# Masked graph attention network with residuals and layer normalisation over sixteen graphs

A Trainium2 kernel in raw Bass, and a series of changes to it. Each change is traced through the code, then its result is given.

For each of 16 graphs of 512 nodes the kernel runs two single-head attention layers, then an eight-head layer, each with a residual and a layer norm. A prologue, a steady loop and a tail walk over score tiles: PE forms scores, transposes and products, ACT takes the exponentials and the high parts of split operands, and DVE does the masks, low parts and, with ACT, the PSUM evacuations. Pool applies the gains and shifts of the layer norms and splits operands into high and low halves, while the SP queue moves data. Three `ps_j` banks carry the jobs that fill the gaps between tiles, and `y_f`, `y_l`, `x0`, `x1` and `x2` are reused from graph to graph. Counted semaphores order the engines, and dependent instructions on one engine too.

## The inputs

The reference program's inputs, by name, type and shape:

~~~text
x: float32 [16, 512, 256]
adj: int32 [16, 512, 512]
L0_gnn_Wq: float32 [2, 128, 256]
L0_gnn_bq: float32 [2, 128]
L0_gnn_Wk: float32 [2, 128, 256]
L0_gnn_bk: float32 [2, 128]
L0_gnn_Wc: float32 [2, 256, 256]
L0_gnn_ln_g: float32 [2, 256]
L0_gnn_ln_b: float32 [2, 256]
L1_gnn_Wq: float32 [256, 256]
L1_gnn_bq: float32 [256]
L1_gnn_Wk: float32 [256, 256]
L1_gnn_bk: float32 [256]
L1_gnn_Wv: float32 [256, 256]
L1_gnn_bv: float32 [256]
L1_gnn_Wo: float32 [256, 256]
L1_gnn_bo: float32 [256]
L1_gnn_gamma: float32 [256]
L1_gnn_beta: float32 [256]
~~~

## The kernel

This version passes the check below. Parts that the changes do not touch are left out, as marked.

~~~python
from contextlib import ExitStack
import concourse.bass as bass
from concourse import mybir
P = 128
NB, N, D = 16, 512, 256
F = 128
H, HD = 8, 32
NT = N // P
DC = D // P
LN_EPS = 1e-5
L0_SCALE = float(F) ** -0.5 / 256
L1_SCALE = float(HD) ** -0.5 / 256
MASKED = -1e33
UP = 16.0
NONE_LEFT = 1e28
SUM_FLOOR = 0.5
LOOP_SLOTS = [("H", 3, "i"), ("H", 4, "i"), ("H", 5, "i"), ("L", 0, "i+2"), ("H", 6, "i"), ("H", 7, "i"),
              ("H", 0, "i+1"), ("H", 1, "i+1"), ("H", 2, "i+1"), ("L", 1, "i+2")]
LOOPS = NB - 2
LOOP_TILES = len(LOOP_SLOTS) * NT
TAIL_SLOTS = [("H", h, "i") for h in range(3, 8)] + [("H", h, "i+1") for h in range(8)]
AHEAD = 4
PT_RING = 5
MASKS = 3
SBANKS = 3
LOOP_JOBS = [
    ("AV", (1, 2), "i+1", 1, (None, None, 0, 1)),
    ("N", None, "i+1", 1, (4,)),
    ("OG", (1, 0), "i", 0, (3, 5, 7)),
    ("R", None, "i", 0, (3,)),
    ("QK", (0, 2), "i+2", 0, (2, 4)),
    ("XW", (2, 0), "i+2", 0, (8, 10)),
    ("QH", (1, 2), "i+1", 0, (12, 13)),
    ("AV", (0, 1), "i+2", 0, (14, 15, 16, 17)),
    ("V", (0, 2), "i+1", 0, (18, 37)),
    ("QH", (2, 0), "i+1", 1, (19, 21)),
    ("N", None, "i+2", 0, (18,)),
    ("R", None, "i", 1, (22,)),
    ("OG", (1, 2), "i", 1, (22, 24, 26)),
    ("QK", (0, 2), "i+2", 1, (27, 28)),
    ("M", None, "i+3", 0, (33,)),
    ("M", None, "i+3", 1, (34,)),
    ("XW", (1, 0), "i+2", 1, (30, 35)),
    ("WO", (0, 2), "i", 0, (32, 34)),
    ("AV", (1, 2), "i+2", 1, (38, 39, None, None)),
]
PRO_BLOCKS = [
    (3, [("L", 0, 0), ("L", 0, 1)],
     [("X", (0, 1), 0, 0), ("S", None, 0, 0), ("QK", (2, 0), 0, 0), ("XW", (1, 2), 0, 0)],
     [("D", None, 0, 0, (1,)),
      ("QK", (0, 1), 1, 0, (0, 0)),
      ("M", None, 1, 0, (0,)),
      ("M", None, 1, 1, (0,)),
      ("AV", (2, 0), 0, 0, (2, 2, 3, 3)),
      ("N", None, 0, 0, (3,)),
      ("XW", (1, 2), 1, 0, (3, 4)),
      ("W", None, 0, 1, (3, 3, 7)),
      ("X", (0, 1), 0, 1, (5, 5)),
      ("B", (2,), 0, 0, (5,)),
      ("QK", (0, 1), 0, 1, (6, 6)),
      ("W", None, 0, 2, (7, None)),
      ("AV", (2, 0), 1, 0, (7, None, None, None))]),
    (3, [("L", 1, 0)],
     [],
     [("AV", (2, 0), 1, 0, (None, 0, 1, 2)),
      ("N", None, 1, 0, (3,)),
      ("XW", (1, 2), 0, 1, (2, 3)),
      ("Z", (0,), 0, 0, (3,)),
      ("AV", (1, 2), 0, 1, (3, 3, 3, 3))]),
    (3, [("L", 1, 1)],
     [("QK", (0, 1), 1, 1), ("N", None, 0, 1), ("W", None, 0, 2, (1,)), ("XW", (2, 0), 1, 1)],
     [("X", (1, 2), 0, 2, (0, 0)),
      ("QH", (0, 1), 0, 0, (1, 1)),
      ("QH", (2, 0), 0, 1, (2, 3)),
      ("V", (1, 2), 0, 0, (3, 3)),
      ("AV", (1, 2), 1, 1, (3, 3, None, None))]),
    (4, [("H", 0, 0), ("H", 1, 0), ("H", 2, 0)],
     [],
     [("M", None, 2, 0, (3,)),
      ("M", None, 2, 1, (5,)),
      ("U", (0,), 0, 0, (4,)),
      ("C", (0,), 0, 0, (6,))]),
]
TAIL_JOBS = [
    ("AV", (1, 2), "i+1", 1, (None, None, 0, 0)),
    ("R", None, "i", 0, (3,)),
    ("N", None, "i+1", 1, (1,)),
# ... lines 88 to 90 left out
    ("OG", (0, 1), "i", 1, (19, 21, 24)),
    ("R", None, "i", 1, (19,)),
    ("V", (2, 1), "i+1", 0, (25, 31)),
    ("WO", (0, 1), "i", 0, (27, 29)),
    ("R", None, "i+1", 0, (34,)),
    ("OG", (2, 0), "i+1", 0, (35, 37, 40)),
    ("R", None, "i+1", 1, (51,)),
    ("OG", (1, 2), "i+1", 1, (51, 51, 51)),
    ("WO", (0, 1), "i+1", 0, (51, 51)),
]
PRO_TILES = NT * sum(len(slots) for _, slots, _, _ in PRO_BLOCKS)
PROMPT = {("QK", 1, 0, 0), ("QK", 1, 0, 1), ("W", 0, 1, 0), ("AV", 0, 0, 2), ("AV", 0, 0, 3), ("X", 0, 1, 0),
          ("X", 0, 1, 1), ("QK", 0, 1, 0), ("QK", 0, 1, 1), ("AV", 1, 0, 2), ("AV", 1, 0, 3), ("X", 0, 2, 0),
          ("X", 0, 2, 1), ("QH", 0, 0, 0), ("QH", 0, 0, 1)}
PARTS = {"AV": 4, "OG": 3, "R": 1, "N": 1, "S": 1, "B": 1, "Z": 1, "U": 1, "C": 1, "D": 1, "M": 1}
PRO_SLOTS = sum(len(slots) for _, slots, _, _ in PRO_BLOCKS)
LOOP_COPIES = [(), (3,), (3,), (), (3,), (), (1, 3), (3,), (), ()]
PRO_COPIES, TAIL_COPIES = [(3,)] * (PRO_SLOTS - 3) + [(1, 3)] * 3, [(3,)] * 5 + [(1, 3)] * 8
DVE_COPIES = PRO_COPIES + LOOP_COPIES * LOOPS + TAIL_COPIES
def graph_attention(nc, x, adj, l0, l1, out):
    fp32, fp16, bf16, i32 = mybir.dt.float32, mybir.dt.float16, mybir.dt.bfloat16, mybir.dt.int32
    ALU, ACT = mybir.AluOpType, mybir.ActivationFunctionType
    ALONG = mybir.AxisListType.X
    x_v = x.rearrange("b (t p) d -> b p t d", p=P)
    adj_v = adj.rearrange("b (t p) k -> b p t k", p=P)
    out_v = out.rearrange("b (t p) d -> b p t d", p=P)
    ctx = ExitStack()
    with ctx:
        def sb(name, shape, dt=fp32):
            return ctx.enter_context(nc.sbuf_tensor(name, shape, dt))
        def sem(name):
            return ctx.enter_context(nc.semaphore(name))
# ... lines 123 to 194 left out
        ps_s = [ctx.enter_context(nc.psum_tensor(f"ps_s{n}", [P, N], fp32)) for n in range(SBANKS)]
        ps_t = [ctx.enter_context(nc.psum_tensor(f"ps_t{n}", [P, NT, P], fp32)) for n in range(2)]
        ps_j = [ctx.enter_context(nc.psum_tensor(f"ps_j{n}", [P, N], fp32)) for n in range(3)]
        bounce = nc.dram_tensor("bounce", [DC, 4, HD, 4, N], fp16).ap()
# ... lines 199 to 229 left out
        wo_up, wo_hi, wo_ready = sem("wo_up"), sem("wo_hi"), sem("wo_ready")
        y_ready = {s: sem(f"y_ready_{s}") for s in "LF"}
        stats_ready = {s: sem(f"stats_ready_{s}") for s in "LF"}
        aggregated = {s: sem(f"aggregated_{s}") for s in "LF"}
        moments_ready = {s: sem(f"moments_ready_{s}") for s in "LF"}
        rstd_ready = {s: sem(f"rstd_ready_{s}") for s in "LF"}
        normed = {s: sem(f"normed_{s}") for s in "LF"}
        gained = {s: sem(f"gained_{s}") for s in "LF"}
        ln_done = {s: sem(f"ln_done_{s}") for s in "LF"}
        xres_ready, out_stored = sem("xres_ready"), sem("out_stored")
        last_rows, last_stored = sem("last_rows"), sem("last_stored")
        floors_in = sem("floors_in")
        waits_passed = sem("waits_passed")
        FIRST = 2
        N_WEIGHTS0_IN = 3
        N_WEIGHTS1_IN = 2 + 3 + 3
        N_BIASES0_IN = 2
        N_BIASES_IN = 3
        N_WEIGHTS_IN = 2 + 2 * 3
        def slots_before(i):
            return sum(len(slots) for _, slots, _, _ in PRO_BLOCKS) + len(LOOP_SLOTS) * i
        def nth(b, l):
            if isinstance(b, int) and b + l == 1:
                return 2 if l else 1
            return 2 * b + l
        def l_buffer(b, l):
            return 1 if isinstance(b, int) and (b, l) == (1, 0) else l
        def sums_buffer(b, l):
            return b if early(b, 2) else l
        def y_of(b, l):
            return y_turn if isinstance(b, int) and (b, l) == (1, 0) else y_l
        def q_and_k(b, l):
            if isinstance(b, int) and (b, l) == (1, 0):
                return xt2[:, 0], xt2[:, 1]
            return qt0[:], kt0[:]
        def by_dve(q, r):
            return r in DVE_COPIES[q]
        def copied(q, r):
            mine = [t for t in range(NT) if by_dve(q, t) == by_dve(q, r)]
            by_dve_before = sum(map(len, DVE_COPIES[:q]))
            before = by_dve_before if by_dve(q, r) else NT * q - by_dve_before
            return copied_dve if by_dve(q, r) else copied_act, before + mine.index(r) + 1
        def pt_of(b, n):
            return pt_h[:, (H * b + n) % PT_RING]
        def scores_bank(pos):
            return pos % SBANKS if pos < LOOP_TILES - 1 else 1
        def scores_since(pos):
            return next(d for d in range(1, LOOP_TILES) if scores_bank((pos - d) % LOOP_TILES) == scores_bank(pos))
        def dma_turn(b, l):
            return (None, 1)[b] + l if b < 2 else nth(b, l) - 1
        def wait_xt(eng, b, l):
            if b == 0:
                eng.wait_ge(x_lo, 2 * (l + 1))
            else:
                eng.wait_ge(xt_in, 16 * dma_turn(b, l))
        def wait_xt2(eng, b):
            if b == 0:
                eng.wait_ge(x_lo, 6)
            else:
                eng.wait_ge(xt2_in, 16 * b)
        def x_parts(l, half):
            return [xt2[:, a, half] if l == 2 else xt[:, l_buffer(0, l), a, half] for a in range(2)]
        def x_tile(b):
            return x2 if isinstance(b, int) and b == 1 else x0
        def x_loaded(b):
            if early(b, 2):
                return (x_in, 16) if b == 0 else (x1_in, 16)
            return x_in, 16 * b
        def adj_tile(b, h):
            return (adj_next if b == 1 else adj_t)[:, 2 * h:2 * h + 2]
        def adj_loaded(b, h):
            return (adj1_in, 32) if b == 1 else (adj_in[h], 16 * max(b, 1))
        def in_pairs(b):
            return b < NB - 1
        def early(count, n):
            return isinstance(count, int) and count < n
        def settle(eng):
            eng.sem_inc(waits_passed, 1)
        def program(walk):
# ... lines 309 to 317 left out
            def named(rows, i):
                graph_of = {"i": i, "i+1": i + 1, "i+2": i + 2, "i+3": i + 3}
                rows = [tuple(graph_of.get(v, v) if isinstance(v, str) else v for v in row) for row in rows]
                return [row for row in rows if NB not in row[2:3]]
            def before_loop_body(i):
                if i == 0:
                    return from_prologue
                return {bank: occupants for bank, occupants in block(0, (), jobs=named(LOOP_JOBS, i - 1)).in_bank.items()}
# ... lines 326 to 331 left out
        class block:
            def __init__(self, q0, slots, pre=(), jobs=(), last=(), before=False, after=None, at=0, ahead=AHEAD, prev=None):
                self.q0, self.slots, self.before, self.after, self.at = q0, slots, before, after, at
                self.n, self.ahead, self.prev = len(slots) * NT, ahead, prev
# ... lines 336 to 357 left out
            def tile(self, k):
                s, r = k // NT, k % NT
                if s < 0:
                    return None if self.prev is None else (self.q0 + s, r, *self.prev, None)
                pos = (self.at + k) % LOOP_TILES
                if s < len(self.slots):
                    return (self.q0 + s, r, *self.slots[s], pos)
                return None if self.after is None else (self.q0 + s, r, *self.after, pos)
            def tiles_at(self, k, ahead):
                first = not self.before and k == 0
                ks = range(0 if first else k + ahead, k + ahead + 1)
                return [t for t in map(self.tile, ks) if t is not None]
            def slot_of(self, kind, n, b):
                for s, (kind_, n_, b_) in enumerate(self.slots):
                    same_graph = b is b_ or (isinstance(b, int) and isinstance(b_, int) and b == b_)
                    if (kind_, n_) == (kind, n) and same_graph:
                        return self.q0 + s
                return self.q0 - 1
            def late_jobs(self, k):
                def prompt(j):
                    return (j[0], *j[2:5]) in PROMPT
                got = [j for j in self.jobs.get(k - 1, ()) if not prompt(j)]
                return got + [j for j in self.jobs.get(k, ()) if k >= self.n - 1 or prompt(j)]
        PART_PAIRS = ((0, 0), (0, 1), (1, 0))
# ... lines 382 to 393 left out
        def _(sp):
            def load_adj(b, h):
                if not early(b, 2):
                    sp.wait_ge(mask_ready, 2 * (0 if early(b, 3) else b - 1) + h + 1)
                    settle(sp)
                sp.dma_start(adj_tile(b, h), adj_v[b][:, 2 * h:2 * h + 2]).then_inc(adj_loaded(b, h)[0], 16)
            def load_raw(name, src, done_in):
                sp.dma_start(raw[name].rearrange("p (c e) -> p c e", c=DC),
                             src.rearrange("(c p) e -> p c e", p=P)).then_inc(done_in, 16)
            def load_layer(l, done_in):
                for name, src, width in (("wq0", l0["Wq"], F), ("wk0", l0["Wk"], F), ("wc0", l0["Wc"], D)):
                    sp.dma_start(raw[name][:, l * DC * width:(l + 1) * DC * width].rearrange("p (c f) -> p c f", c=DC),
                                 src[l].rearrange("(c p) f -> p c f", p=P)).then_inc(done_in, 16)
            def load_x(b):
                if not early(b, 2):
                    sp.wait_ge(y_ready["L"], 2 * nth(0 if early(b, 3) else b - 1, 0) + 2)
                    settle(sp)
                sp.dma_start(x_tile(b)[:], x_v[b]).then_inc(x_loaded(b)[0], 16)
            def turn_x(b, l):
                L = nth(b, l)
# ... lines 414 to 418 left out
                if early(b, 2) and l == 1:
                    sp.wait_ge(done["XW"], 2 * L)
                    settle(sp)
                elif not early(b, 2):
                    sp.wait_ge(done["XW"], 2 * (L - 1))
                    settle(sp)
                if dma_turn(b, l) > 1:
# ... lines 426 to 510 left out
            for t in range(NT):
                sp.wait_ge(last_rows, t + 1)
                sp.dma_start(out_v[NB - 1][:, t], y_f[:, t]).then_inc(last_stored, 16)
            sp.wait_ge(last_stored, 16 * NT)
        @blk.gpsimd
        def _(pool):
            pool.memset(ident[:], 1.0).then_inc(ident_zero, 1)
            pool.memset(minus_half[:], -0.5).then_inc(half_in, 1)
            pool.memset(sum_l[:, :, :, 1:2], SUM_FLOOR).then_inc(floors_in, 1)
            pool.memset(zero[:], 0.0).then_inc(floors_in, 1)
            pool.memset(sum_l[:, :, :, 2:3], 1.0).then_inc(floors_in, 1)
            for s in "LF":
                pool.memset(moments[s][:, :, 2:3], LN_EPS).then_inc(floors_in, 1)
            pool.wait_ge(ident_zero, 1)
            pool.affine_select(out=ident[:], in_=ident[:], compare_op=ALU.is_equal, fill=0.0, base=0,
                               pattern=[[-1, P]], channel_multiplier=1).then_inc(ident_in, 1)
            def rstd_of(s, c):
                pool.wait_ge(moments_ready[s], c + 1)
                pool.tensor_tensor(rstd[s][:], var_eps[s][:], minus_half[:], ALU.pow).then_inc(rstd_ready[s], 1)
            def gain_and_shift(s, c, y, norm, dst):
                g = gain[:, norm:norm + 1, :].to_broadcast([P, NT, D])
                h = shift[:, norm:norm + 1, :].to_broadcast([P, NT, D])
                pool.tensor_tensor(dst[:], y[:], g, ALU.mult).then_inc(gained[s], 1)
                pool.wait_ge(gained[s], c + 1)
                if norm == 1 and early(c, 3):
                    pool.wait_ge(shift_ready, 1)
                pool.tensor_tensor(dst[:], dst[:], h, ALU.add).then_inc(shifted if norm == 0 else ln_done[s], 1)
            def split(src, dst, high, ready, n):
                src = src[:].rearrange("p t (c k) -> p c t k", c=DC)
                pool.tensor_copy(dst[:, 0], src).then_inc(high, 1)
                if ready is not None:
                    pool.wait_ge(high, n + 1)
                    pool.tensor_tensor(dst[:, 1], src, dst[:, 0], ALU.subtract).then_inc(ready, 1)
            def split_x(b):
                pool.wait_ge(*x_loaded(b))
                settle(pool)
                if not early(b, 2):
                    pool.wait_ge(xt_in, 16 * dma_turn(b - 1, 0))
                    settle(pool)
                split(x_tile(b), xs, xs_hi, xs_ready, b - 1)
            def split_y(b, l):
                rstd_of("L", nth(b, l))
                pool.wait_ge(normed["L"], nth(b, l) + 1)
                settle(pool)
                if b == 0:
                    return
                if b > 1:
                    pool.wait_ge(xt2_in, 16 * (b - 1))
                    settle(pool)
                if l == 1:
                    pool.wait_ge(xt_in, 16 * dma_turn(b, 1))
                    settle(pool)
                split(y_of(b, l), ys, ys_hi, ys_ready, dma_turn(b, l) - 1)
            def add_bx(b, dst):
                if early(b, 1):
                    pool.wait_ge(bias_ready, 1)
                    settle(pool)
                pool.wait_ge(shifted, b + 1)
                spread = (y_f if early(b, 2) else y_l)[:]
                for t in range(NT):
                    last = pool.tensor_scalar(spread[:, t], bx1[:], zero[:], has_l[:, b % 2, t:t + 1], ALU.add, ALU.mult)
                last.then_inc(bx_spread, 1)
                pool.wait_ge(bx_spread, b + 1)
                last = pool.tensor_tensor(dst[:], dst[:], spread, ALU.add)
                last.then_inc(ln_done["L"], 1)
            def layer_norm_l0(b, l, dst):
                split_y(b, l)
                gain_and_shift("L", nth(b, l), y_l, l, dst)
            def split_wo():
                pool.tensor_scalar(wo1[:], wo1[:], UP, None, ALU.mult).then_inc(wo_up, 1)
                pool.wait_ge(wo_up, 1)
                pool.tensor_copy(wo_h[:, 0], wo1[:]).then_inc(wo_hi, 1)
                pool.wait_ge(wo_hi, 1)
                pool.tensor_tensor(wo_h[:, 1], wo1[:], wo_h[:, 0], ALU.subtract).then_inc(wo_ready, 1)
            def split_o(b, g):
                pool.wait_ge(ot_ready, FIRST + 2 * b + g + 1)
                settle(pool)
                if not early(b, 1):
                    pool.wait_ge(done["WO"], 2 * b)
                    settle(pool)
                pool.tensor_copy(ot_h[:, 0, g], ot[:, g]).then_inc(ot_hi, 1)
                pool.wait_ge(ot_hi, 2 * b + g + 1)
                pool.tensor_tensor(ot_h[:, 1, g], ot[:, g], ot_h[:, 0, g], ALU.subtract).then_inc(ot_lo, 1)
            def residual(b):
                pool.wait_ge(ln_done["L"], 2 * NB if isinstance(b, int) and b == NB - 1 else 2 * b + 3)
                settle(pool)
                pool.tensor_copy(y_f[:], x2[:]).then_inc(xres_ready, 1)
            def finish(b):
                rstd_of("F", b)
# ... lines 600 to 603 left out
                                              rstd["F"][:, t:t + 1], ALU.add, ALU.mult)
                last.then_inc(normed["F"], 1)
                pool.wait_ge(normed["F"], b + 1)
                gain_and_shift("F", b, y_f, 2, y_f)
                pool.wait_ge(ln_done["F"], b + 1)
                pool.dma_start(out_v[b], y_f[:]).then_inc(out_stored, 16)
                pool.wait_ge(out_stored, 16 * (b + 1))
            split_x(1)
            pool.wait_ge(weights_in, 16 * N_WEIGHTS_IN)
            split_wo()
            pool.tensor_tensor(shift[:, 1], shift[:, 1], bo1, ALU.add).then_inc(bo_added, 1)
            pool.wait_ge(bo_added, 1)
            layer_norm_l0(0, 0, x1)
            add_bx(0, x1)
            split_y(1, 0)
            split_y(0, 1)
            pool.wait_ge(weights_ready, 3)
            pool.tensor_tensor(y_f[:], y_turn, gain[:, 0:1, :].to_broadcast([P, NT, D]), ALU.mult)\
                .then_inc(gained["L"], 1)
            pool.wait_ge(y_ready["L"], 2 * nth(0, 1) + 2)
            settle(pool)
            pool.wait_ge(gained["L"], nth(1, 0) + 1)
            pool.tensor_tensor(x1[:], y_f[:], shift[:, 0:1, :].to_broadcast([P, NT, D]), ALU.add)\
                .then_inc(shifted, 1)
            add_bx(1, x1)
            pool.tensor_tensor(x2[:], y_l[:], gain[:, 1:2, :].to_broadcast([P, NT, D]), ALU.mult)\
                .then_inc(gained["L"], 1)
            split_x(2)
            pool.wait_ge(gained["L"], nth(0, 1) + 1)
            pool.wait_ge(shift_ready, 1)
            pool.tensor_tensor(x2[:], x2[:], shift[:, 1:2, :].to_broadcast([P, NT, D]), ALU.add)\
                .then_inc(ln_done["L"], 1)
            for i in range(LOOPS - 1):
                residual(i)
                layer_norm_l0(i + 1, 1, x2)
                split_o(i, 0)
                layer_norm_l0(i + 2, 0, x1)
                split_o(i, 1)
                split_x(i + 3)
                add_bx(i + 2, x1)
                finish(i)
            residual(LOOPS - 1)
# ... lines 646 to 659 left out
        def _(pe):
            def bank(index, occupants):
                for name, b, l, half in occupants:
                    if name == "B":
                        pe.wait_ge(bias_ready, 1)
                    if name == "Z":
                        pe.wait_ge(head_bias_ready, 1)
                    if name == "U":
                        pe.wait_ge(bv_ready, 1)
                    if name == "X":
                        pe.wait_ge(x_lo, 2 * l + half + 1)
                    if name == "C":
                        pe.wait_ge(shift_ready, 1)
                    if name == "QK":
                        pe.wait_ge(qk_ready, 2 * nth(b, l) + half + 1)
                    if name == "XW":
                        pe.wait_ge(xw_ready, 2 * nth(b, l) + half + 1)
                    if name == "AV":
                        pe.wait_ge(y_ready["L"], 2 * nth(b, l) + half + 1)
                    if name == "QH":
                        pe.wait_ge(lo_ready["QK"[half]], DC * b + l + 1)
                    if name == "V":
                        pe.wait_ge(v_ready, 2 * b + half + 1)
                    if name == "OG":
                        pe.wait_ge(rb_ready if half else ot_ready, FIRST + 2 * b + l + 1)
                    if name == "WO":
                        pe.wait_ge(y_ready["F"], FIRST + 2 * b + half + 1)
                return ps_j[index]
            def scores(q, r, kind, n, b, pos):
# ... lines 689 to 693 left out
                if kind == "L":
                    if r == 0:
                        pe.wait_ge(qk_ready, 2 * nth(b, n) + 2)
                    q_t, k_t = q_and_k(b, n)
                    for n_, (a, c) in enumerate(PART_PAIRS):
# ... lines 699 to 706 left out
            def split_product(dst, lhs, rhs, chunks=DC, more=False):
                terms = [(a, c, e) for e in range(chunks) for a, c in PART_PAIRS]
                for n, (a, c, e) in enumerate(terms):
                    last = pe.matmul(dst, lhs(a, e), rhs(c, e), start=n == 0,
                                     stop=n == len(terms) - 1 and not more)
                return last
            def transposes(q, r, kind, n, b, pos, before_last):
                pe.wait_ge(exps, NT * q + r + 1)
                if before_last is not None and before_last[2] == "L":
                    r_, l, b_ = before_last[1], before_last[3], before_last[4]
                    pe.wait_ge(pt_lo_ready, NT * nth(b_, l) + r_ + 1)
                if not early(NT * q + r, 2):
                    pe.wait_ge(*(copied(q, r - 2) if r >= 2 else copied(q - 1, r + 2)))
                for t in range(NT):
                    last = pe.transpose(ps_t[r % 2][:, t], probs[:, r, t * P:(t + 1) * P], ident[:])
                last.then_inc(transposed, 1)
            def job(name, banks, b, l, half, before, blk_):
                L = nth(b, l)
                def shift_through(sums, n, w, c0, shift_n):
                    for c in range(DC):
                        last = pe.matmul(sums[:, n:n + 1], w(c)[:, c0:c0 + P],
                                         shift_c[:, shift_n, c:c + 1], start=c == 0, stop=c == DC - 1)
                    return last
                if name == "X":
                    if half == 0:
                        if l == 0:
                            pe.wait_ge(x_in, 16)
                        else:
                            pe.wait_ge(normed["L"], nth(0, l - 1) + 1)
                    out_bank = bank(banks[half], before)
                    for t in range(NT):
# ... lines 738 to 774 left out
                if name == "QK":
# ... lines 776 to 778 left out
                    if early(b, 2) and l == 1 and half == 0:
                        pe.wait_ge(weights_ready, 1)
                    out_bank = bank(banks[half], before)
                    w = (wq0, wk0)[half]
                    last = split_product(out_bank[:], lambda a, c: w[:, a, l, c], lambda a, c: xt[:, l_buffer(b, l), a, c])
                    last.then_inc(done["QK"], 1)
                if name == "AV":
                    r = half
                    pe.wait_ge(pt_lo_ready, NT * L + r + 1)
                    if r == 0:
                        pe.wait_ge(xw_ready, 2 * L + 2)
                    out_bank = bank(banks[r // 2], before if r % 2 == 0 else ())
                    at = (r % 2) * D
                    last = split_product(out_bank[:, at:at + D], lambda a, t: pt_l[:, a, t, r * P:(r + 1) * P],
                                         lambda a, t: xw[:, a, t], NT)
                    last.then_inc(done["AV"], 1)
                if name == "XW":
                    wait_xt(pe, b, l)
                    out_bank = bank(banks[half], before)
                    if early(L, 1):
                        pe.wait_ge(weights0_ready, 3)
                    if early(b, 1) and l == 1:
                        pe.wait_ge(weights_ready, 2)
                    for t in range(2):
                        at = (2 * half + t) * P
                        last = split_product(out_bank[:, t * D:(t + 1) * D], lambda a, c: xt[:, l_buffer(b, l), a, c, at:at + P],
                                             lambda a, c: wc0[:, a, l, c])
                    last.then_inc(done["XW"], 1)
                if name == "QH":
                    wait_xt2(pe, b)
                    if early(b, 1) and half == 0:
                        pe.wait_ge(weights_in, 16 * N_WEIGHTS_IN)
                        pe.wait_ge(weights_ready, 3)
                    out_bank = bank(banks[half], before)
                    w = (wq1, wk1)[half]
                    last = split_product(out_bank[:], lambda a, c: w[:, a, c, l * P:(l + 1) * P],
                                         lambda a, c: xt2[:, a, c])
                    last.then_inc(done["QK"[half]], 1)
                if name == "V":
                    wait_xt2(pe, b)
                    out_bank = bank(banks[half], before)
                    for t in range(2):
                        at = (2 * half + t) * P
                        last = split_product(out_bank[:, t * D:(t + 1) * D],
                                             lambda a, c: xt2[:, a, c, at:at + P], lambda a, c: wv1[:, a, c])
# ... lines 824 to 864 left out
            def walk(b_):
                for j in b_.pre:
                    job(*j, b_)
                for k in range(b_.n):
# ... lines 869 to 873 left out
                    transposes(*b_.tile(k), b_.tile(k - 2))
# ... lines 875 to 882 left out
        def _(act):
            def exp(q, r, kind, n, b, pos):
                tile = NT * q + r
                act.wait_ge(masked, tile + 1)
                if not early(tile, 4):
                    act.wait_ge(transposed, tile - 3)
                nm, total = (nm_l, sum_l[:, :, :, 0]) if kind == "L" else (nm_h, sum_h)
                n = sums_buffer(b, n) if kind == "L" else n
                act.activation(probs[:, r], masked_s[:, r], ACT.Exp, bias=nm[:, n, r:r + 1], scale=-1.0,
                               accum_out=total[:, n, r:r + 1]).then_inc(exps, 1)
            def copy_tile(q, r, kind, n, b, pos):
                act.wait_ge(transposed, NT * q + r + 1)
                dst = (pt_l[:, 0] if kind == "L" else pt_of(b, n))[:, :, r * P:(r + 1) * P]
                act.activation(dst, ps_t[r % 2][:], ACT.Copy).then_inc(copied_act, 1)
            def job(name, banks, b, l, half, before, blk_):
                L = nth(b, l)
                if name == "S":
                    act.wait_ge(weights0_in, 16 * N_WEIGHTS0_IN)
                    for full, part, _ in split_weights[0]:
                        act.activation(part(0), full, ACT.Copy, scale=UP).then_inc(weights_hi, 1)
                    act.wait_ge(bias0_ready, 1)
                if name == "W" and half == 0:
                    act.wait_ge(scaled, 1)
                    for full, part, width in split_weights[l]:
                        for c in range(DC):
                            at = slice(c * width, (c + 1) * width)
                            act.activation(part(0)[:, at], full[:, at], ACT.Copy, scale=gain_up[:, l - 1, c:c + 1])\
                                .then_inc(weights_hi, 1)
                if name == "R":
                    act.wait_ge(r_h_ready, 2 * b + l + 1)
# ... lines 913 to 922 left out
                if name == "QK":
                    act.wait_ge(done["QK"], 2 * L + half + 1)
                    dst, bias = q_and_k(b, l)[half], (bq0, bk0)[half]
                    if early(b, 1) and l == 1:
                        act.wait_ge(bias_ready, 1)
                    act.activation(dst[:, 0], bank, ACT.Identity, bias=bias[:, l:l + 1]).then_inc(qk_hi, 1)
                if name == "XW":
                    act.wait_ge(done["XW"], 2 * L + half + 1)
                    act.activation(xw[:, 0, 2 * half:2 * half + 2].rearrange("p t e -> p (t e)"), bank, ACT.Copy,
                                   scale=1 / UP)\
# ... lines 933 to 937 left out
                if name == "QH":
                    act.wait_ge(done["QK"[half]], DC * b + l + 1)
                    if not early(b, 1):
                        act.wait_ge(bounced[half][l], 16 * b)
# ... lines 942 to 944 left out
                    act.activation(parts[:, l, 2 * half], bank, ACT.Identity, bias=bias[:, l:l + 1])\
                        .then_inc(hi_ready["QK"[half]], 1)
                if name == "OG" and half == 2:
                    g = l
# ... lines 949 to 951 left out
            def walk(b_):
                for j in b_.pre:
                    job(*j, b_)
                for k in range(b_.n):
                    for t in b_.tiles_at(k, b_.ahead - 2):
                        exp(*t)
                    copy_now(b_, k)
                    for j in b_.late_jobs(k):
                        job(*j, b_)
            def copy_now(b_, k):
                t = b_.tile(k)
                if not by_dve(*t[:2]):
                    copy_tile(*t)
# ... lines 965 to 967 left out
        def _(dve):
# ... lines 969 to 984 left out
            def copy_tile(q, r, kind, n, b, pos):
                dve.wait_ge(transposed, NT * q + r + 1)
                dst = (pt_l[:, 0] if kind == "L" else pt_of(b, n))[:, :, r * P:(r + 1) * P]
                dve.tensor_copy(dst, ps_t[r % 2][:]).then_inc(copied_dve, 1)
            def low_tile(q, r, kind, n, b, pos):
                dve.wait_ge(transposed, NT * q + r + 1)
                dve.wait_ge(*copied(q, r))
                at = slice(r * P, (r + 1) * P)
                low_part(pt_l[:, 1, :, at], ps_t[r % 2][:], pt_l[:, 0, :, at], pt_lo_ready)
            def statistics(s, c, y, half):
# ... lines 995 to 998 left out
                if half == 1:
# ... lines 1000 to 1006 left out
                    dve.tensor_reduce(var_eps[s][:], moments[s][:, :, 1:3], ALONG, ALU.add)\
                        .then_inc(moments_ready[s], 1)
            def low_part(dst, full, high, ready):
                dve.tensor_tensor(dst, full, high, ALU.subtract).then_inc(ready, 1)
            def low_weights(n, which=range(3)):
                for m, (full, part, width) in enumerate(split_weights[n]):
                    if m not in which:
                        continue
                    if n == 0:
                        dve.wait_ge(weights_hi, m + 1)
                        last = dve.scalar_tensor_tensor(part(1), full, UP, part(0), ALU.mult, ALU.subtract)
                        last.then_inc(weights0_ready, 1)
                    else:
                        for c in range(DC):
                            at = slice(c * width, (c + 1) * width)
                            dve.wait_ge(weights_hi, 3 + (3 * (n - 1) + m) * DC + c + 1)
                            last = dve.scalar_tensor_tensor(part(1)[:, at], full[:, at], gain_up[:, n - 1, c:c + 1],
                                                            part(0)[:, at], ALU.mult, ALU.subtract)
                if n:
                    last.then_inc(weights_ready, 1)
            def make_mask(b, h):
                dve.wait_ge(*adj_loaded(b, h))
                settle(dve)
                dve.tensor_scalar(masks[b % MASKS][:, 2 * h:2 * h + 2], adj_tile(b, h), 0.0, MASKED, ALU.is_equal,
                                  ALU.mult).then_inc(mask_ready, 1)
            def job(name, banks, b, l, half, before, blk_):
                L = nth(b, l)
                if name == "S":
                    low_weights(0)
                    dve.wait_ge(biases0_in, 16 * N_BIASES0_IN)
                    dve.tensor_scalar(bq0[:, 0:1], bq0[:, 0:1], UP, None, ALU.mult)
                    dve.tensor_scalar(bk0[:, 0:1], bk0[:, 0:1], UP, None, ALU.mult).then_inc(bias0_ready, 1)
                    make_mask(0, 0)
                    make_mask(0, 1)
                if name == "D":
                    dve.wait_ge(weights1_in, 16 * N_WEIGHTS1_IN)
                    dve.tensor_scalar(gain_up[:], gain_c[:], UP, None, ALU.mult).then_inc(scaled, 1)
                    dve.tensor_copy(shift_wide, shift_c[:].unsqueeze(3).to_broadcast([P, 2, DC, P]))\
                        .then_inc(wide_ready, 1)
# ... lines 1046 to 1055 left out
                if name == "Z":
# ... lines 1057 to 1062 left out
                    dve.tensor_scalar(bq1[:], bq1[:], UP, None, ALU.mult)
                    dve.tensor_scalar(bk1[:], bk1[:], UP, None, ALU.mult).then_inc(head_bias_ready, 1)
                if name == "U":
                    dve.wait_ge(bv_sums, 1)
                    dve.tensor_copy(bv_wide[:], ps_j[banks[0]][:, 0:2].unsqueeze(2).to_broadcast([P, DC, P])).then_inc(bv_ready, 1)
                if name == "C":
                    dve.wait_ge(bv_through, 1)
                    dve.wait_ge(bo_added, 1)
                    dve.scalar_tensor_tensor(shift[:, 1], ps_j[banks[0]][:, 0:D], 1 / UP, shift[:, 1], ALU.mult,
                                             ALU.add).then_inc(shift_ready, 1)
                if name == "W" and half:
                    dve.wait_ge(scaled, 1)
                    low_weights(l, range(3) if l == 2 else ((0, 1), (2,))[half - 1])
                if name == "M":
                    make_mask(b, l)
                if name in "SDBCZUWM":
                    return
                if name == "N":
                    dve.wait_ge(rstd_ready["L"], L + 1)
                    y = y_of(b, l)
                    for t in range(NT):
                        last = dve.tensor_scalar(y[:, t], y[:, t], minus_mean["L"][:, t:t + 1],
                                                 rstd["L"][:, t:t + 1], ALU.add, ALU.mult)
                    last.then_inc(normed["L"], 1)
                    return
                if name == "R":
                    g = l
                    G = 2 * b + g
# ... lines 1091 to 1101 left out
                if name == "QK":
                    dve.wait_ge(qk_hi, 2 * L + half + 1)
                    dst, bias = q_and_k(b, l)[half], (bq0, bk0)[half]
                    dve.scalar_tensor_tensor(dst[:, 1], bank, bias[:, l:l + 1], dst[:, 0],
                                             ALU.add, ALU.subtract).then_inc(qk_ready, 1)
                if name == "XW":
                    dve.wait_ge(xw_hi, 2 * L + half + 1)
                    dve.scalar_tensor_tensor(xw[:, 1, nts], two, 1 / UP, xw[:, 0, nts], ALU.mult,
                                             ALU.subtract).then_inc(xw_ready, 1)
                if name == "AV" and half % 2 == 1:
                    if half == 1:
                        dve.wait_ge(done["AV"], NT * L + 2)
                        dve.wait_ge(exps, NT * (blk_.slot_of("L", l, b) + 1))
                        if early(L, 1):
                            dve.wait_ge(floors_in, 5)
                        if l == 0:
                            dve.tensor_reduce(has_l[:, b % 2], sum_l[:, sums_buffer(b, l), :, 0:3:2], ALONG, ALU.min)
                        dve.tensor_reduce(some_l[:], sum_l[:, sums_buffer(b, l), :, 0:2], ALONG, ALU.max).then_inc(some_ready, 1)
                        dve.wait_ge(some_ready, L + 1)
                        dve.reciprocal(r_l[:], some_l[:]).then_inc(r_l_ready, 1)
                        dve.wait_ge(r_l_ready, L + 1)
                        if (b, l) == (1, 0):
                            dve.wait_ge(bo_added, 1)
                        elif not early(L, 1):
                            dve.wait_ge(gained["L"], 1 if (b, l) == (0, 1) else L)
                        if l == 0:
                            dve.wait_ge(*x_loaded(b))
                        else:
                            dve.wait_ge(ln_done["L"], nth(b, 0) + 1)
                    dve.wait_ge(done["AV"], NT * L + half + 1)
                    src = x1 if l else x_tile(b)
                    for t in range(2):
# ... lines 1134 to 1145 left out
                if name == "OG" and half == 2:
                    g = l
                    dve.wait_ge(done["O"], 2 * (2 * b + g + 1))
                    dve.wait_ge(rb_ready, FIRST + 2 * b + g + 1)
                    dve.tensor_tensor(ot[:, g], ps_j[banks[0]][:], rb[:], ALU.mult).then_inc(ot_ready, 1)
                if name == "WO":
                    dve.wait_ge(done["WO"], 2 * b + half + 1)
# ... lines 1153 to 1156 left out
            def walk(b_):
                for j in b_.pre:
                    job(*j, b_)
                for k in range(b_.n):
                    for t in b_.tiles_at(k, b_.ahead - 1):
                        mask(*t)
                    t = b_.tile(k)
# ... lines 1164 to 1174 left out
            for t in range(NT):
                dve.scalar_tensor_tensor(y_f[:, t], y_f[:, t], minus_mean["F"][:, t:t + 1], gain[:, 2],
                                         ALU.add, ALU.mult).then_inc(normed["F"], 1)
            dve.wait_ge(rstd_ready["F"], NB)
            for t in range(NT):
                dve.wait_ge(normed["F"], NB - 1 + t + 1)
                dve.scalar_tensor_tensor(y_f[:, t], y_f[:, t], rstd["F"][:, t:t + 1], shift[:, 2],
                                         ALU.mult, ALU.add).then_inc(last_rows, 1)
def kernel(**inputs):
    import numpy as _np
# ... lines 1185 to 1189 left out
    def dram(name, a):
        a = _np.ascontiguousarray(a)
        arrays[name] = a
        return nc.dram_tensor(name, a.shape, _mybir.dt.from_np(a.dtype), kind="ExternalInput").ap()
    def arr(name):
        return _np.asarray(inputs[name])
# ... lines 1196 to 1220 left out
    out = nc.dram_tensor("out_dram", arrays["x_dram"].shape, _mybir.dt.float32, kind="ExternalOutput").ap()
# ... lines 1222 to 1225 left out
~~~

## The check

Each version is built for the chip and then run in the instruction-level simulator with its race detector on. The run must end, and the outputs must be finite and agree with the reference within bounds. A version can fail by a data race (a PSUM bank conflict among them), a semaphore race, a deadlock, NaN or inf, wrong values, a read of memory that it has not written, or a refusal by the build. The simulator fills memory that was never written with NaN and refuses most reads of bytes that still belong to an earlier tile.

## Change 1, to the kernel above

~~~diff
--- before.py
+++ after.py
@@ -54,25 +54,24 @@
       ("AV", (2, 0), 0, 0, (2, 2, 3, 3)),
       ("N", None, 0, 0, (3,)),
       ("XW", (1, 2), 1, 0, (3, 4)),
-      ("W", None, 0, 1, (3, 3, 7)),
-      ("X", (0, 1), 0, 1, (5, 5)),
-      ("B", (2,), 0, 0, (5,)),
-      ("QK", (0, 1), 0, 1, (6, 6)),
-      ("W", None, 0, 2, (7, None)),
-      ("AV", (2, 0), 1, 0, (7, None, None, None))]),
+      ("B", (0,), 0, 0, (4,)),
+      ("W", None, 0, 1, (3, 4)),
+      ("X", (1, 0), 0, 1, (4, 4)),
+      ("QK", (1, 0), 0, 1, (6, 6)),
+      ("W", None, 0, 2, (5, None)),
+      ("AV", (2, 1), 1, 0, (7, None, None, None))]),
     (3, [("L", 1, 0)],
      [],
-     [("AV", (2, 0), 1, 0, (None, 0, 1, 2)),
+     [("AV", (2, 1), 1, 0, (None, 0, 1, 2)),
+      ("XW", (0, 2), 0, 1, (2, 3)),
       ("N", None, 1, 0, (3,)),
-      ("XW", (1, 2), 0, 1, (2, 3)),
-      ("Z", (0,), 0, 0, (3,)),
-      ("AV", (1, 2), 0, 1, (3, 3, 3, 3))]),
+      ("Z", (1,), 0, 0, (3,)),
+      ("AV", (0, 2), 0, 1, (3, 3, 3, 3))]),
     (3, [("L", 1, 1)],
-     [("QK", (0, 1), 1, 1), ("N", None, 0, 1), ("W", None, 0, 2, (1,)), ("XW", (2, 0), 1, 1)],
-     [("X", (1, 2), 0, 2, (0, 0)),
-      ("QH", (0, 1), 0, 0, (1, 1)),
-      ("QH", (2, 0), 0, 1, (2, 3)),
-      ("V", (1, 2), 0, 0, (3, 3)),
+     [("QK", (1, 0), 1, 1), ("N", None, 0, 1), ("XW", (2, 2), 1, 1, (0,)), ("X", (1, 0), 0, 2),
+      ("XW", (2, 2), 1, 1, (1,)), ("QH", (1, 0), 0, 0)],
+     [("QH", (2, 1), 0, 1, (1, 2)),
+      ("V", (0, 2), 0, 0, (2, 3)),
       ("AV", (1, 2), 1, 1, (3, 3, None, None))]),
     (4, [("H", 0, 0), ("H", 1, 0), ("H", 2, 0)],
      [],
@@ -100,8 +99,8 @@
 ]
 PRO_TILES = NT * sum(len(slots) for _, slots, _, _ in PRO_BLOCKS)
 PROMPT = {("QK", 1, 0, 0), ("QK", 1, 0, 1), ("W", 0, 1, 0), ("AV", 0, 0, 2), ("AV", 0, 0, 3), ("X", 0, 1, 0),
-          ("X", 0, 1, 1), ("QK", 0, 1, 0), ("QK", 0, 1, 1), ("AV", 1, 0, 2), ("AV", 1, 0, 3), ("X", 0, 2, 0),
-          ("X", 0, 2, 1), ("QH", 0, 0, 0), ("QH", 0, 0, 1)}
+          ("X", 0, 1, 1), ("QK", 0, 1, 0), ("QK", 0, 1, 1), ("AV", 1, 0, 2), ("AV", 1, 0, 3), ("B", 0, 0, 0),
+          ("W", 0, 1, 1), ("XW", 0, 1, 0)}
 PARTS = {"AV": 4, "OG": 3, "R": 1, "N": 1, "S": 1, "B": 1, "Z": 1, "U": 1, "C": 1, "D": 1, "M": 1}
 PRO_SLOTS = sum(len(slots) for _, slots, _, _ in PRO_BLOCKS)
 LOOP_COPIES = [(), (3,), (3,), (), (3,), (), (1, 3), (3,), (), ()]
@@ -239,6 +238,7 @@
         xres_ready, out_stored = sem("xres_ready"), sem("out_stored")
         last_rows, last_stored = sem("last_rows"), sem("last_stored")
         floors_in = sem("floors_in")
+        weights_up, low_weights_ready = sem("weights_up"), sem("low_weights_ready")
         waits_passed = sem("waits_passed")
         FIRST = 2
         N_WEIGHTS0_IN = 3
@@ -565,17 +565,29 @@
                 if early(b, 1):
                     pool.wait_ge(bias_ready, 1)
                     settle(pool)
-                pool.wait_ge(shifted, b + 1)
                 spread = (y_f if early(b, 2) else y_l)[:]
                 for t in range(NT):
                     last = pool.tensor_scalar(spread[:, t], bx1[:], zero[:], has_l[:, b % 2, t:t + 1], ALU.add, ALU.mult)
                 last.then_inc(bx_spread, 1)
                 pool.wait_ge(bx_spread, b + 1)
+                pool.wait_ge(shifted, b + 1)
                 last = pool.tensor_tensor(dst[:], dst[:], spread, ALU.add)
                 last.then_inc(ln_done["L"], 1)
             def layer_norm_l0(b, l, dst):
                 split_y(b, l)
                 gain_and_shift("L", nth(b, l), y_l, l, dst)
+            def low_weights(n, m):
+                full, part, width = split_weights[n][m]
+                up = y_f[:].rearrange("p t d -> p (t d)")[:, m % 2 * DC * D:m % 2 * DC * D + DC * width]
+                pool.wait_ge(scaled, 1)
+                pool.wait_ge(weights_hi, 3 + (3 * (n - 1) + m + 1) * DC)
+                settle(pool)
+                for c in range(DC):
+                    at = slice(c * width, (c + 1) * width)
+                    last = pool.tensor_scalar(up[:, at], full[:, at], gain_up[:, n - 1, c:c + 1], None, ALU.mult)
+                last.then_inc(weights_up, 1)
+                pool.wait_ge(weights_up, 1 if n == 1 else m + 2)
+                pool.tensor_tensor(part(1), up, part(0), ALU.subtract).then_inc(low_weights_ready, 1)
             def split_wo():
                 pool.tensor_scalar(wo1[:], wo1[:], UP, None, ALU.mult).then_inc(wo_up, 1)
                 pool.wait_ge(wo_up, 1)
@@ -613,13 +625,19 @@
             split_wo()
             pool.tensor_tensor(shift[:, 1], shift[:, 1], bo1, ALU.add).then_inc(bo_added, 1)
             pool.wait_ge(bo_added, 1)
-            layer_norm_l0(0, 0, x1)
+            split_y(0, 0)
+            pool.wait_ge(weights_ready, 1)
+            low_weights(1, 2)
+            gain_and_shift("L", nth(0, 0), y_l, 0, x1)
             add_bx(0, x1)
+            low_weights(2, 0)
+            low_weights(2, 1)
             split_y(1, 0)
-            split_y(0, 1)
-            pool.wait_ge(weights_ready, 3)
+            low_weights(2, 2)
+            pool.wait_ge(low_weights_ready, 4)
             pool.tensor_tensor(y_f[:], y_turn, gain[:, 0:1, :].to_broadcast([P, NT, D]), ALU.mult)\
                 .then_inc(gained["L"], 1)
+            split_y(0, 1)
             pool.wait_ge(y_ready["L"], 2 * nth(0, 1) + 2)
             settle(pool)
             pool.wait_ge(gained["L"], nth(1, 0) + 1)
@@ -798,7 +816,7 @@
                     if early(L, 1):
                         pe.wait_ge(weights0_ready, 3)
                     if early(b, 1) and l == 1:
-                        pe.wait_ge(weights_ready, 2)
+                        pe.wait_ge(low_weights_ready, 1)
                     for t in range(2):
                         at = (2 * half + t) * P
                         last = split_product(out_bank[:, t * D:(t + 1) * D], lambda a, c: xt[:, l_buffer(b, l), a, c, at:at + P],
@@ -808,7 +826,7 @@
                     wait_xt2(pe, b)
                     if early(b, 1) and half == 0:
                         pe.wait_ge(weights_in, 16 * N_WEIGHTS_IN)
-                        pe.wait_ge(weights_ready, 3)
+                        pe.wait_ge(low_weights_ready, 4)
                     out_bank = bank(banks[half], before)
                     w = (wq1, wk1)[half]
                     last = split_product(out_bank[:], lambda a, c: w[:, a, c, l * P:(l + 1) * P],
@@ -1072,7 +1090,7 @@
                                              ALU.add).then_inc(shift_ready, 1)
                 if name == "W" and half:
                     dve.wait_ge(scaled, 1)
-                    low_weights(l, range(3) if l == 2 else ((0, 1), (2,))[half - 1])
+                    low_weights(l, (0, 1))
                 if name == "M":
                     make_mask(b, l)
                 if name in "SDBCZUWM":
~~~

The change re-plans the prologue jobs and `ps_j` banks, moves some low-part weight work to Pool with `y_f` as scratch, and puts `add_bx`'s `shifted` wait after the spread. Two things are to be checked: whether `add_bx(1, x1)` writes its spread into `y_f` only after the add into `x1` has read it, and whether `low_weights(2, 0)` writes `y_f` only after `add_bx(0, x1)` has read it.

For graph 1, `pool.tensor_tensor(x1[:], y_f[:], ...)` reads `y_f` and raises `shifted` to 2. `add_bx(1, x1)` skips the `bias_ready` wait, because `early(1, 1)` is false, and issues four `pool.tensor_scalar(spread[:, t], ...)` writes of `y_f`. The `shifted` wait now stands behind them, and `gained["L"]` at 2 comes from an instruction older than the read. That write is unordered.

`add_bx(0, x1)` ends in an add that reads all 4 x 256 columns of `y_f`. Its own waits, `bx_spread` and `shifted` at 1, count instructions ahead of the add. `low_weights(2, 0)` waits for `scaled` at 1 from DVE and `weights_hi` at 3 + 4 x 2 = 11 from ACT, then writes `y_f` from column 0. No wait covers the add's read. Pool reaches this pair before graph 1's, so the race detector meets it first. By the Trainium skill's "GPSIMD Engine Reference", each Q7 core finishes its own 16 partitions before its next instruction, so the detector's rule breaks here and not a chip's data.

Verdict: it fails with a data race.

Result: the version failed with a data race.

~~~text
RaceCondition: Single-core race (core 0)
WRITE(y_f) without proper synchronization with prior op READ(y_f) which is Pool instruction #30, but this WRITE is only synchronized with Pool instructions through #29.
Prior Instruction I-1341 :  PL TensorTensor wait:S[shifted]>=1 out=[dt.float32@x1_set:[[1024, 128], [1, 1024]]] in=[dt.float32@x1_set:[[1024, 128], [1, 1024]], dt.float32@y_f_set:[[1024, 128], [1, 1024]]] op=AluOpType.add  update:S[ln_done_L]++1
[cut]
~~~

## Change 2, to the kernel above

This one passes the check and is taken as given; some later changes start from it.

~~~diff
--- before.py
+++ after.py
@@ -54,25 +54,24 @@
       ("AV", (2, 0), 0, 0, (2, 2, 3, 3)),
       ("N", None, 0, 0, (3,)),
       ("XW", (1, 2), 1, 0, (3, 4)),
-      ("W", None, 0, 1, (3, 3, 7)),
-      ("X", (0, 1), 0, 1, (5, 5)),
-      ("B", (2,), 0, 0, (5,)),
-      ("QK", (0, 1), 0, 1, (6, 6)),
-      ("W", None, 0, 2, (7, None)),
-      ("AV", (2, 0), 1, 0, (7, None, None, None))]),
+      ("B", (0,), 0, 0, (4,)),
+      ("W", None, 0, 1, (3, 4)),
+      ("X", (1, 0), 0, 1, (4, 4)),
+      ("QK", (1, 0), 0, 1, (6, 6)),
+      ("W", None, 0, 2, (5, None)),
+      ("AV", (2, 1), 1, 0, (7, None, None, None))]),
     (3, [("L", 1, 0)],
      [],
-     [("AV", (2, 0), 1, 0, (None, 0, 1, 2)),
+     [("AV", (2, 1), 1, 0, (None, 0, 1, 2)),
+      ("XW", (0, 2), 0, 1, (2, 3)),
       ("N", None, 1, 0, (3,)),
-      ("XW", (1, 2), 0, 1, (2, 3)),
-      ("Z", (0,), 0, 0, (3,)),
-      ("AV", (1, 2), 0, 1, (3, 3, 3, 3))]),
+      ("Z", (1,), 0, 0, (3,)),
+      ("AV", (0, 2), 0, 1, (3, 3, 3, 3))]),
     (3, [("L", 1, 1)],
-     [("QK", (0, 1), 1, 1), ("N", None, 0, 1), ("W", None, 0, 2, (1,)), ("XW", (2, 0), 1, 1)],
-     [("X", (1, 2), 0, 2, (0, 0)),
-      ("QH", (0, 1), 0, 0, (1, 1)),
-      ("QH", (2, 0), 0, 1, (2, 3)),
-      ("V", (1, 2), 0, 0, (3, 3)),
+     [("QK", (1, 0), 1, 1), ("N", None, 0, 1), ("XW", (2, 2), 1, 1, (0,)), ("X", (1, 0), 0, 2),
+      ("XW", (2, 2), 1, 1, (1,)), ("QH", (1, 0), 0, 0)],
+     [("QH", (2, 1), 0, 1, (1, 2)),
+      ("V", (0, 2), 0, 0, (2, 3)),
       ("AV", (1, 2), 1, 1, (3, 3, None, None))]),
     (4, [("H", 0, 0), ("H", 1, 0), ("H", 2, 0)],
      [],
@@ -100,8 +99,8 @@
 ]
 PRO_TILES = NT * sum(len(slots) for _, slots, _, _ in PRO_BLOCKS)
 PROMPT = {("QK", 1, 0, 0), ("QK", 1, 0, 1), ("W", 0, 1, 0), ("AV", 0, 0, 2), ("AV", 0, 0, 3), ("X", 0, 1, 0),
-          ("X", 0, 1, 1), ("QK", 0, 1, 0), ("QK", 0, 1, 1), ("AV", 1, 0, 2), ("AV", 1, 0, 3), ("X", 0, 2, 0),
-          ("X", 0, 2, 1), ("QH", 0, 0, 0), ("QH", 0, 0, 1)}
+          ("X", 0, 1, 1), ("QK", 0, 1, 0), ("QK", 0, 1, 1), ("AV", 1, 0, 2), ("AV", 1, 0, 3), ("B", 0, 0, 0),
+          ("W", 0, 1, 1), ("XW", 0, 1, 0)}
 PARTS = {"AV": 4, "OG": 3, "R": 1, "N": 1, "S": 1, "B": 1, "Z": 1, "U": 1, "C": 1, "D": 1, "M": 1}
 PRO_SLOTS = sum(len(slots) for _, slots, _, _ in PRO_BLOCKS)
 LOOP_COPIES = [(), (3,), (3,), (), (3,), (), (1, 3), (3,), (), ()]
@@ -239,6 +238,7 @@
         xres_ready, out_stored = sem("xres_ready"), sem("out_stored")
         last_rows, last_stored = sem("last_rows"), sem("last_stored")
         floors_in = sem("floors_in")
+        weights_up, low_weights_ready = sem("weights_up"), sem("low_weights_ready")
         waits_passed = sem("waits_passed")
         FIRST = 2
         N_WEIGHTS0_IN = 3
@@ -571,11 +571,24 @@
                     last = pool.tensor_scalar(spread[:, t], bx1[:], zero[:], has_l[:, b % 2, t:t + 1], ALU.add, ALU.mult)
                 last.then_inc(bx_spread, 1)
                 pool.wait_ge(bx_spread, b + 1)
+                pool.wait_ge(shifted, b + 1)
                 last = pool.tensor_tensor(dst[:], dst[:], spread, ALU.add)
                 last.then_inc(ln_done["L"], 1)
             def layer_norm_l0(b, l, dst):
                 split_y(b, l)
                 gain_and_shift("L", nth(b, l), y_l, l, dst)
+            def low_weights(n, m):
+                full, part, width = split_weights[n][m]
+                up = y_f[:].rearrange("p t d -> p (t d)")[:, m % 2 * DC * D:m % 2 * DC * D + DC * width]
+                pool.wait_ge(scaled, 1)
+                pool.wait_ge(weights_hi, 3 + (3 * (n - 1) + m + 1) * DC)
+                settle(pool)
+                for c in range(DC):
+                    at = slice(c * width, (c + 1) * width)
+                    last = pool.tensor_scalar(up[:, at], full[:, at], gain_up[:, n - 1, c:c + 1], None, ALU.mult)
+                last.then_inc(weights_up, 1)
+                pool.wait_ge(weights_up, 1 if n == 1 else m + 2)
+                pool.tensor_tensor(part(1), up, part(0), ALU.subtract).then_inc(low_weights_ready, 1)
             def split_wo():
                 pool.tensor_scalar(wo1[:], wo1[:], UP, None, ALU.mult).then_inc(wo_up, 1)
                 pool.wait_ge(wo_up, 1)
@@ -613,13 +626,20 @@
             split_wo()
             pool.tensor_tensor(shift[:, 1], shift[:, 1], bo1, ALU.add).then_inc(bo_added, 1)
             pool.wait_ge(bo_added, 1)
-            layer_norm_l0(0, 0, x1)
+            split_y(0, 0)
+            pool.wait_ge(weights_ready, 1)
+            low_weights(1, 2)
+            gain_and_shift("L", nth(0, 0), y_l, 0, x1)
             add_bx(0, x1)
+            pool.wait_ge(ln_done["L"], 1)
+            low_weights(2, 0)
+            low_weights(2, 1)
             split_y(1, 0)
-            split_y(0, 1)
-            pool.wait_ge(weights_ready, 3)
+            low_weights(2, 2)
+            pool.wait_ge(low_weights_ready, 4)
             pool.tensor_tensor(y_f[:], y_turn, gain[:, 0:1, :].to_broadcast([P, NT, D]), ALU.mult)\
                 .then_inc(gained["L"], 1)
+            split_y(0, 1)
             pool.wait_ge(y_ready["L"], 2 * nth(0, 1) + 2)
             settle(pool)
             pool.wait_ge(gained["L"], nth(1, 0) + 1)
@@ -798,7 +818,7 @@
                     if early(L, 1):
                         pe.wait_ge(weights0_ready, 3)
                     if early(b, 1) and l == 1:
-                        pe.wait_ge(weights_ready, 2)
+                        pe.wait_ge(low_weights_ready, 1)
                     for t in range(2):
                         at = (2 * half + t) * P
                         last = split_product(out_bank[:, t * D:(t + 1) * D], lambda a, c: xt[:, l_buffer(b, l), a, c, at:at + P],
@@ -808,7 +828,7 @@
                     wait_xt2(pe, b)
                     if early(b, 1) and half == 0:
                         pe.wait_ge(weights_in, 16 * N_WEIGHTS_IN)
-                        pe.wait_ge(weights_ready, 3)
+                        pe.wait_ge(low_weights_ready, 4)
                     out_bank = bank(banks[half], before)
                     w = (wq1, wk1)[half]
                     last = split_product(out_bank[:], lambda a, c: w[:, a, c, l * P:(l + 1) * P],
@@ -1072,7 +1092,7 @@
                                              ALU.add).then_inc(shift_ready, 1)
                 if name == "W" and half:
                     dve.wait_ge(scaled, 1)
-                    low_weights(l, range(3) if l == 2 else ((0, 1), (2,))[half - 1])
+                    low_weights(l, (0, 1))
                 if name == "M":
                     make_mask(b, l)
                 if name in "SDBCZUWM":
~~~

## Change 3, on top of change 2

~~~diff
--- before.py
+++ after.py
@@ -571,7 +571,6 @@
                     last = pool.tensor_scalar(spread[:, t], bx1[:], zero[:], has_l[:, b % 2, t:t + 1], ALU.add, ALU.mult)
                 last.then_inc(bx_spread, 1)
                 pool.wait_ge(bx_spread, b + 1)
-                pool.wait_ge(shifted, b + 1)
                 last = pool.tensor_tensor(dst[:], dst[:], spread, ALU.add)
                 last.then_inc(ln_done["L"], 1)
             def layer_norm_l0(b, l, dst):
@@ -631,7 +630,6 @@
             low_weights(1, 2)
             gain_and_shift("L", nth(0, 0), y_l, 0, x1)
             add_bx(0, x1)
-            pool.wait_ge(ln_done["L"], 1)
             low_weights(2, 0)
             low_weights(2, 1)
             split_y(1, 0)
~~~

The change removes the second `shifted` wait in `add_bx`, and the `ln_done["L"]` wait between `add_bx(0, x1)` and `low_weights(2, 0)`. Two things are to be checked: whether the `shifted` wait at the head of `add_bx` alone orders the final add after the write of `dst`, and whether `low_weights(2, 0)` writes `y_f` only after that add has finished reading it.

`add_bx(0, x1)` still passes, ahead of its spread, `pool.wait_ge(shifted, b + 1)`, a wait for 1. That count is raised by the second operation of `gain_and_shift`, on completing its write of `x1`. Graph 1 waits for 2, raised by the `pool.tensor_tensor(x1[:], y_f[:], ...)` ahead of its call. The four spread writes that follow go to `y_f`, so the head wait alone orders the final add behind the write of `dst`.

That add reads `x1` and all 1024 columns of `y_f`, and raises `ln_done["L"]` to 1. The last Pool count awaited before it is `bx_spread` at 1, raised by the fourth spread write, one instruction earlier. `low_weights(2, 0)` comes next and waits for `scaled` at 1 (DVE) and `weights_hi` at 11 (ACT); both are raised by first-block jobs that need nothing from the add. It then writes `y_f` from column 0 with the add's read unconfirmed. Each Q7 core works through its own 16 partitions in order, so a chip keeps its data, but the race detector asks for a semaphore and finds none.

Verdict: it fails with a data race.

Result: the version failed with a data race.

~~~text
RaceCondition: Single-core race (core 0)
WRITE(y_f) without proper synchronization with prior op READ(y_f) which is Pool instruction #30, but this WRITE is only synchronized with Pool instructions through #29.
Prior Instruction I-1341 :  PL TensorTensor wait:S[bx_spread]>=1 out=[dt.float32@x1_set:[[1024, 128], [1, 1024]]] in=[dt.float32@x1_set:[[1024, 128], [1, 1024]], dt.float32@y_f_set:[[1024, 128], [1, 1024]]] op=AluOpType.add  update:S[ln_done_L]++1
[cut]
~~~

## Change 4, to the kernel above

~~~diff
--- before.py
+++ after.py
@@ -1113,7 +1113,7 @@
                         dve.wait_ge(done["AV"], NT * L + 2)
                         dve.wait_ge(exps, NT * (blk_.slot_of("L", l, b) + 1))
                         if early(L, 1):
-                            dve.wait_ge(floors_in, 5)
+                            dve.wait_ge(floors_in, 4)
                         if l == 0:
                             dve.tensor_reduce(has_l[:, b % 2], sum_l[:, sums_buffer(b, l), :, 0:3:2], ALONG, ALU.min)
                         dve.tensor_reduce(some_l[:], sum_l[:, sums_buffer(b, l), :, 0:2], ALONG, ALU.max).then_inc(some_ready, 1)
~~~

The change lowers DVE's wait on `floors_in`, ahead of the first reductions over `sum_l`, from five to four. Two things are to be checked: whether a count of four guarantees that both constant columns of `sum_l` and that of `moments["L"]` are written before DVE reads them, and whether another wait orders the memset of `moments["F"]` before DVE's first read of it.

Pool raises `floors_in` five times: for `sum_l` column 1, `zero`, `sum_l` column 2, `moments["L"]` and `moments["F"]`. By the Trainium skill's "GPSIMD Engine Reference", a Q7 core starts an instruction after finishing its share of the one before, and an instruction completes when all eight cores are done. The increments therefore land in program order, and the fourth belongs to `moments["L"]`. DVE's reductions read columns `0:3:2` and `0:2`; column 0 is ACT's `accum_out`, covered by the `exps` wait. Four thus covers both constant columns and that of `moments["L"]`.

`moments["F"]` is read in `dve.tensor_reduce(var_eps[s][:], moments[s][:, :, 1:3], ALONG, ALU.add)` for the rows of a `WO` job, and `WO` stands nowhere in `PRO_BLOCKS`. In the prologue, `AV` of graph 1, layer 0 and job `C` both execute `dve.wait_ge(bo_added, 1)`. Pool issues the `bo_added` addition after all five memsets, so its increment shows the fifth complete before any `WO` begins.

Verdict: it passes the check.

Result: the version passed the check.

## Change 5, on top of change 2

~~~diff
--- before.py
+++ after.py
@@ -571,7 +571,6 @@
                     last = pool.tensor_scalar(spread[:, t], bx1[:], zero[:], has_l[:, b % 2, t:t + 1], ALU.add, ALU.mult)
                 last.then_inc(bx_spread, 1)
                 pool.wait_ge(bx_spread, b + 1)
-                pool.wait_ge(shifted, b + 1)
                 last = pool.tensor_tensor(dst[:], dst[:], spread, ALU.add)
                 last.then_inc(ln_done["L"], 1)
             def layer_norm_l0(b, l, dst):
~~~

The change removes the second of the two `shifted` waits in `add_bx`, the one between the `bx_spread` wait and the final add. Two things are to be checked: whether the `shifted` wait at the head of `add_bx` orders the final add after the write of `dst` at every call, and whether nothing issued between that wait and the add writes `dst`.

`shifted` rises once per graph, from the operation that writes the shifted `x1`: the second half of `gain_and_shift` with norm 0 for graph 0 and graphs i + 2, and `pool.tensor_tensor(x1[:], y_f[:], ...)` for graph 1. In the printed calls each raise stands ahead of its `add_bx`, whose head waits for b + 1: 1, 2, then i + 3 in the loop. No printed line lowers the count, so once the head wait passes, the removed line asked for nothing more. The add follows the write of `dst`.

Between the head wait and the add Pool issues four `pool.tensor_scalar(spread[:, t], ...)`, which write `y_f` for b below 2 and `y_l` after that, while `dst` is `x1` in each printed call. In the printed lines DVE takes `x1` only as `src`, and `load_x` fills `x2` or `x0`. `bx_spread` at b + 1 orders the spread before the add. After graph 0's add, `pool.wait_ge(ln_done["L"], 1)` still stands before `low_weights(2, 0)` reuses `y_f`. Nothing in that interval writes `dst`.

Verdict: it passes the check.

Result: the version passed the check.
